# A change to a kernel

A Trainium2 kernel in raw Bass. Each change is traced through the code before it is run; then its result is given, and at the end why.

## The inputs

From the reference program:

~~~python
kernel_name = 'mk_seq_postln_d2_jaxref_r8_da7a6e'
~~~

The reference program's inputs, by name, type and shape:

~~~text
L0_attn_x: float32 [2, 2048, 128]
L0_attn_ln_g: float32 [128]
L0_attn_ln_b: float32 [128]
L0_attn_f_in_w: float32 [512, 128]
L0_attn_f_conv_w: float32 [256, 4]
L0_attn_f_conv_b: float32 [256]
L0_attn_f_xproj_w: float32 [96, 256]
L0_attn_f_dt_w: float32 [256, 64]
L0_attn_f_dt_b: float32 [256]
L0_attn_f_Alog: float32 [256, 16]
L0_attn_f_D: float32 [256]
L0_attn_f_out_w: float32 [128, 256]
L0_attn_b_in_w: float32 [512, 128]
L0_attn_b_conv_w: float32 [256, 4]
L0_attn_b_conv_b: float32 [256]
L0_attn_b_xproj_w: float32 [96, 256]
L0_attn_b_dt_w: float32 [256, 64]
L0_attn_b_dt_b: float32 [256]
L0_attn_b_Alog: float32 [256, 16]
L0_attn_b_D: float32 [256]
L0_attn_b_out_w: float32 [128, 256]
L0_ffn_router_w: float32 [128, 8]
L0_ffn_up_w: float32 [7, 128, 512]
L0_ffn_gate_w: float32 [7, 128, 512]
L0_ffn_down_w: float32 [7, 512, 128]
L0_ffn_shared_up_w: float32 [128, 512]
L0_ffn_shared_gate_w: float32 [128, 512]
L0_ffn_shared_down_w: float32 [512, 128]
L1_attn_w_qkv: float32 [128, 512]
L1_attn_b_qkv: float32 [512]
L1_attn_w_g: float32 [128, 256]
L1_attn_b_g: float32 [256]
L1_attn_w_p: float32 [256, 128]
L1_attn_b_p: float32 [128]
L1_ffn_Wr: float32 [8, 128]
L1_ffn_br: float32 [8]
L1_ffn_W1: float32 [8, 512, 128]
L1_ffn_b1: float32 [8, 512]
L1_ffn_W2: float32 [8, 128, 512]
L1_ffn_b2: float32 [8, 128]
~~~

## The kernel

This version passes the check below. Parts that the changes do not touch are left out, as marked.

~~~python
import concourse.bass as bass
from concourse import mybir
from contextlib import ExitStack
import numpy as np
F32, BF16, U32, I32 = mybir.dt.float32, mybir.dt.bfloat16, mybir.dt.uint32, mybir.dt.int32
ALU, ACT, AX = mybir.AluOpType, mybir.ActivationFunctionType, mybir.AxisListType
ds = bass.ds
P = 128
B, T, D = 2, 2048, 128
NT = B * T // P
TB = T // P
DI, NS, RK, TAPS = 256, 16, 64, 4
HALO = TAPS - 1
CH = 512
NCH = B * T // CH
HF = DI // P
FF, NE = 512, 8
FK = FF // P
ST = NT + NE - 1
GC = TB // 2
GT = NT // 2
SG = GT + NE - 1
NH, DK, DV = 8, 16, 32
EV = NH * DV
EPS = 1e-5
UNITS = 2 * NCH
# ... lines 27 to 33 stand in the diff
HQ = P // 2
SLOTS, DAS, BG = 4, 4, 2
HHS, HCS = 6, 4
LAG = 4
SPREAD = 0.7285826634011618
FACTORS = ((0.9233720474324719, 0.5983295270873473), (-0.5618955766453696, 1.062684925042419))
LN2 = 0.6931471805599453
W_U = 0
W_Z = W_U + TAPS * DI
W_X = W_Z + DI
W_DT = W_X + HF * P
W_O = W_DT + DI
W_CB = W_O + HF * D
W_DB = W_CB + HF
W_D = W_DB + HF
W_A = W_D + HF
W_N = W_A + HF * NS
RC_REV = 0
RC_RUN = RC_REV + NE
RC_MULT = RC_RUN + NE * NT
RC_ONE = RC_MULT + NT
RC_J = RC_ONE + NE
RC_RUN1 = RC_J + 2 * SG
RC_N = RC_RUN1 + NE * GT
def flat(t):
    return t.rearrange("p a c -> p (a c)")
def view(t, n, w, off=0):
    return t[:, off:off + n * w].rearrange("p (n w) -> p n w", n=n)
def by_batch(t):
    return t.rearrange("p (b c) d -> p b c d", b=B)
def build(nc, a, out):
    pe, v, act, g, sy = nc.tensor, nc.vector, nc.scalar, nc.gpsimd, nc.sync
    with ExitStack() as ctx:
        def sem(name):
            return ctx.enter_context(nc.semaphore(name))
        used = {}
        def unused(name):
            used[name] = used.get(name, 0) + 1
            return name if used[name] == 1 else f"{name}_{used[name]}"
        def sb(scope, name, shape, dt=F32):
            return scope.enter_context(nc.sbuf_tensor(unused(name), shape, dt))
        def bank(scope, name, n=1):
            return scope.enter_context(nc.psum_tensor(unused(name), [P, n * 512], F32))
        s_phase = sem("phase_done")
        phases = [0]
        def phase_end(done=(pe, v, act, g, sy)):
            phases[0] += len(done)
            for e in done:
                e.drain().then_inc(s_phase, 1)
            for e in (pe, v, act, g, sy):
                e.wait_ge(s_phase, phases[0])
        bx = sb(ctx, "residual", [P, NT, D])
        ident = sb(ctx, "ident", [P, P])
        number = sb(ctx, "number", [P, NT])
        eps = sb(ctx, "eps", [P, 1])
        rw0 = sb(ctx, "rw0", [P, 32])
        stats = sb(ctx, "stats", [P, NT, 6])
        moments = sb(ctx, "moments", [P, NT, 2])
        rstd = sb(ctx, "rstd", [P, NT])
        shift = sb(ctx, "shift", [P, NT])
        xsorted = [nc.dram_tensor(f"xsorted{layer}", (n * P, D + 1), F32, kind="Internal").ap() for layer, n in enumerate((ST, 2 * SG))]
        PADS = [(rows, first, min(first + 6 * P, n * P)) for rows, n in zip(xsorted, (ST, 2 * SG)) for first in range(0, n * P, 6 * P)]
        bcrows = nc.dram_tensor("bcrows", (UNITS, 2 * NS, CH), F32, kind="Internal").ap()
        ytoken = nc.dram_tensor("ytoken", ((NT + 2 * SG) * P, D), F32, kind="Internal").ap()
        s_x = [sem(f"x_in{k}") for k in range(4)]
        s_const, s_eps = sem("const_in"), sem("eps_and_halo_set")
        s_stats, s_mom, s_root = sem("tile_stats"), sem("moments_made"), sem("roots_made")
        s_rstd, s_shift = sem("rstd_made"), sem("shift_made")
        s_nv, s_ns, s_ng = sem("normed_by_vector"), sem("normed_by_scalar"), sem("normed_by_gpsimd")
        count = {"stats": 0, "mom": 0, "root": 0, "rstd": 0, "shift": 0, "nv": 0, "ns": 0, "ng": 0}
        def vector_stats(tiles):
            for t in tiles:
                v.bn_stats(stats[:, t, :], bx[:, t, :]).then_inc(s_stats, 1)
            count["stats"] += len(tiles)
        def vector_moments(tiles):
            v.wait_ge(s_stats, count["stats"])
            for t in tiles:
                i = v.bn_aggr(moments[:, t, :], stats[:, t, :])
            i.then_inc(s_mom, 1)
            count["mom"] += 1
# ... lines 114 to 153 left out
        def layer0_mamba():
# ... lines 155 to 173 left out
            with ExitStack() as k:
# ... lines 175 to 216 left out
                def pair_of(s):
                    return s // NS * len(PAIRS) + BY_P.index(s % NS) // 2
                def handed():
                    order = [("square", 0, f, h) for f in range(2) for h in range(HF)] + [("relu", 0, h) for h in range(HF)]
                    for s in range(STEPS):
                        m, n = s // NS, s % NS
                        if n in BY_P:
                            order += [("flow", pair_of(s), BY_P.index(n) % 2, j) for j in range(2)]
# ... lines 225 to 258 left out
                def made(by, s):
                    return s // NS * len(by) + (by.index(s % NS) if s % NS in by else len(by)) + 1
# ... lines 261 to 263 left out
                def scanned(s):
                    k = s % NS
                    return (turn["flow", pair_of(s), HF - 1, BY_P.index(k) % 2] if k in BY_P else turn["step", s, HF - 1]) + 1
                def by_vector(s):
                    return s % NS in BY_V
                def by_pe(s):
                    return s % NS in BY_P
# ... lines 271 to 277 left out
                def mamba_tensor():
# ... lines 279 to 350 left out
                    def spread_b(s):
                        m, n = s // NS, s % NS
                        if made(BY_V, s) >= 2:
                            pe.wait_ge(s_db, made(BY_V, s) - 1)
                        pe.wait_ge(s_turnk, min(turned_count(m, 2) + (1 if n - 2 > BT_AT else 0), turned_count(UNITS - 1, 2)))
                        pe.matmul(pb[:, :], sel[:, n:n + 1].broadcast_to([P, P]), crow[m % 2][:, :], start=True, stop=True).then_inc(s_b, 1)
                    def turn_b(m):
                        pe.wait_ge(s_crow, m + 1)
                        if m >= 1:
                            pe.wait_ge(s_db, before(BY_V, NS * (m - 1) + BT_AT + 2))
# ... lines 361 to 364 left out
                    def turn_dtu(m, h):
                        pe.wait_ge(s_dtu, m + 1)
                        if m >= 1:
                            pe.wait_ge(s_db, len(BY_V) * m)
# ... lines 369 to 372 left out
                    def inflow(s):
                        m, k, h = s // NS, pair_of(s), BY_P.index(s % NS) % 2
# ... lines 375 to 385 left out
                    def add_up(s):
# ... lines 387 to 393 left out
                        if n in DD_AT:
                            h, m = DD_AT.index(n), s // NS
# ... lines 396 to 439 left out
                    for s in range(STEPS):
# ... lines 441 to 443 left out
                        if s + 2 < STEPS and by_vector(s + 2):
                            spread_b(s + 2)
                        if s + 1 < STEPS and by_pe(s + 1) and n not in (10, 11):
# ... lines 447 to 464 left out
                    for s in range(STEPS - LAG, STEPS):
# ... lines 466 to 469 left out
                def mamba_scalar():
# ... lines 471 to 483 left out
                    def keep_rows(m):
                        act.wait_ge(s_xp, m + 1)
                        if m >= 2:
                            act.wait_ge(s_cout, 16 * (m - 1))
                            act.wait_ge(s_b, len(BY_V) * (m - 1))
# ... lines 489 to 558 left out
                    def decays(s):
# ... lines 560 to 564 left out
                        if by_pe(s):
                            k, h = pair_of(s), BY_P.index(n) % 2
                            for j in range(2):
                                q = 4 * k + 2 * h + j
                                if q >= DAS:
                                    k0, j0 = (q - DAS) // 4, (q - DAS) % 4
                                    act.wait_ge(s_taken, turn["flow", k0, j0 // 2, j0 % 2] + 1)
                                a = W_A + h * NS + PAIRS[k % len(PAIRS)][j]
                                act.activation(da[q % DAS][:, :], dt[m % 2][:, h, :], ACT.Exp, scale=wd[m % 2][:, a:a + 1]).then_inc(s_slot, 1)
                        else:
                            for h in range(HF):
                                i = turn["step", s, h]
                                act.wait_ge(s_taken, free(i))
                                act.activation(pa[i % SLOTS][:, :], dt[m % 2][:, h, :], ACT.Exp,
                                               scale=wd[m % 2][:, W_A + h * NS + n:W_A + h * NS + n + 1]).then_inc(s_slot, 1)
                    def keep_b(m):
                        act.wait_ge(s_turned, turned_count(m, 0))
                        if m >= 2:
                            act.wait_ge(s_dg, len(PAIRS) * (m - 1))
                        act.activation(bt[m % 2][:, :, :], view(pb, 4, P)[:, :, 0:NS], ACT.Identity).then_inc(s_turnk, 1)
                    def keep_dtu(m, h):
                        act.wait_ge(s_turned, turned_count(m, 1 + h))
                        act.activation(dtut[:, :, h * P:(h + 1) * P], view(pb, 4, P), ACT.Identity).then_inc(s_turnk, 1)
                    def keep_sum(m):
                        act.wait_ge(s_ysum, NS * (m + 1))
                        if m >= 1:
                            act.wait_ge(s_yback, HF * m)
                        act.activation(yt[:, :], py[:, :], ACT.Identity).then_inc(s_yt, 1)
                    def keep_state(s):
                        if not followed(s // NS):
                            return
                        act.wait_ge(s_taken, scanned(s))
                        act.activation(st[:, s // NS % 2, s % NS, :], hh[s % HHS][:, :, CH - 1], ACT.Identity).then_inc(s_st, 1)
                    def roots(tiles, made):
                        act.wait_ge(s_mom, made)
                        t = slice(tiles.start, tiles.stop)
                        act.activation(rstd[:, t], moments[:, t, 1], ACT.Sqrt, bias=eps[:, 0:1]).then_inc(s_root, 1)
                        count["root"] += 1
                    def keep_turned(e):
                        act.wait_ge(s_xturn, e + 1)
                        act.activation(turned_to(e), turn_bank(e), ACT.Identity, bias=lnp[:, 1:2], scale=lnp[:, 0:1]).then_inc(s_xt, 1)
                    def decay_rates(i):
                        act.wait_ge(s_w[i], 48)
                        act.activation(wd[i][:, W_A:W_N], wd[i][:, W_A:W_N], ACT.Exp).then_inc(s_wset, 1)
                    def d_times_u(m):
                        if m + 1 < UNITS:
                            act.wait_ge(s_slot, slot_count(turn["relu", m + 1, HF - 1]))
                        for h in range(HF):
                            i = act.activation(rx[:, h, :], uz[m % 2][:, h, :], ACT.Identity, scale=wd[m % 2][:, W_D + h:W_D + h + 1])
                        i.then_inc(s_wset, 1)
                    def first_silu(h):
                        act.wait_ge(s_pre, h + 1)
                        i = act.activation(uz[0][:, h, :], pre[:, h, :], ACT.Silu)
                        if h == HF - 1:
                            i.then_inc(s_uz, 1)
                    act.wait_ge(s_eps, 1)
                    act.activation(ab[:, 0, 0:1], eps[:, 0:1], ACT.Sqrt)
                    roots(range(0, 4), 1)
                    act.wait_ge(s_small, 96)
                    keep_turned(0)
                    decay_rates(0)
                    act.wait_ge(s_const, 16)
                    act.activation(ident2[:, :], ident[:, :], ACT.Identity, scale=2.0).then_inc(s_wset, 1)
                    roots(range(4, TB), 2)
                    keep_pre(0, 0)
                    first_silu(0)
                    keep_pre(0, 1)
                    first_silu(1)
                    roots(range(TB, NT), 3)
                    act.activation(ab[:, 0, 0:1], eps[:, 0:1], ACT.Sigmoid)
                    keep_rows(0)
                    first_abs(0)
                    first_abs(1)
                    sigmoid(0)
                    z_squared(0)
                    square(0, 0)
                    act.wait_ge(s_pre, 4)
                    square(0, 1)
                    relu_again(0)
                    keep_pre(1, 0)
                    keep_b(0)
                    decays(0)
# ... lines 647 to 653 stand in the diff
                            keep_b(s // NS + 1)
                        if s % NS < HF:
                            keep_dtu(s // NS, s % NS)
                        if s % NS == PAIRS[0][0] - 1:
                            decays(s + 2)
                        if s >= 2:
                            keep_state(s - 2)
                        if s == 1:
                            keep_pre(1, 1)
                        if s in (0, 2):
                            keep_turned(3 + s)
                            keep_turned(4 + s)
                        if s == 3:
                            keep_turned(7)
# ... lines 668 to 674 stand in the diff
                            if n == 1:
                                act.wait_ge(s_mom, mom0 + 6)
                                roots_to(0, pq)
                            if n == 6:
                                act.activation(xn[:, :, D], number[:, :], ACT.Identity).then_inc(s_ns, 1)
                                count["ns"] += 1
                                act.wait_ge(s_shift, shift0 + 1)
                            if 6 <= n < 12:
                                first = 4 * ORDER[n - 6]
                                scalar_normed(xn, range(first, first + 4))
                    keep_state(STEPS - 2)
                    keep_state(STEPS - 1)
                    act.wait_ge(s_mom, mom0 + 7)
                    roots_to(1, pq)
                    act.wait_ge(s_shift, shift0 + 2)
                    scalar_normed(xn, range(NT - 4, NT))
                    keep_sum(UNITS - 1)
                    collect(UNITS - 1)
                def mamba_vector():
                    def factor(m, f):
                        for h in range(HF):
                            i = turn["square", m, f, h]
                            v.wait_ge(s_slot, slot_count(i))
                            if f > 0:
                                v.wait_ge(s_taken, turn["square", m, f - 1, h] + 1)
                            v.scalar_tensor_tensor(dt[m % 2][:, h, :], pa[i % SLOTS][:, :], FACTORS[f][1],
                                                   ab[:, h, :] if f == 0 else dt[m % 2][:, h, :], ALU.add, ALU.mult).then_inc(s_taken, 1)
                    def finish(m):
                        for h in range(HF):
                            i = turn["relu", m, h]
                            v.wait_ge(s_slot, slot_count(i))
                            v.wait_ge(s_taken, turn["square", m, 1, h] + 1)
                            v.tensor_tensor(dt[m % 2][:, h, :], pa[i % SLOTS][:, :], dt[m % 2][:, h, :], ALU.add).then_inc(s_taken, 1)
                    def prep(m, n):
                        if m < UNITS:
                            if n in (10, 11):
                                factor(m, n - 10)
                            if n == 12:
                                finish(m)
                    def inflow(s):
                        m = s // NS
                        if s % NS == BY_V[0]:
                            v.wait_ge(s_dtu, m + 1)
                        v.wait_ge(s_b, made(BY_V, s))
                        if s >= HHS:
                            v.wait_ge(s_hc, s - HHS + 1)
                            v.wait_ge(s_st, kept_states(s - HHS))
                        v.tensor_tensor(hh[s % HHS][:, :, :], dtu[m % 2][:, :, :],
                                        pb[:, :].unsqueeze(1).broadcast_to([P, HF, CH]), ALU.mult).then_inc(s_db, 1)
                    def scan(s):
                        m, n = s // NS, s % NS
                        first = m // 2 % (NCH // B) == 0
                        if n == 0 and not first:
                            v.wait_ge(s_st, kept_states(NS * (m - 1) - 1))
                        if by_pe(s):
                            k, h = pair_of(s), BY_P.index(n) % 2
                            own = PAIRS[k % len(PAIRS)]
                            if h == 0 and NS * m + own[1] >= HHS:
                                v.wait_ge(s_hc, NS * m + own[1] - HHS + 1)
                                v.wait_ge(s_st, kept_states(NS * m + own[1] - HHS))
                            v.wait_ge(s_pin, 2 * k + h + 1)
                            for j, nj in enumerate(own):
                                i, q = turn["flow", k, h, j], 4 * k + 2 * h + j
                                v.wait_ge(s_slot, slot_count(i))
                                inflows = pa2[i // 2 % (SLOTS // 2)][:, j::2]
                                v.tensor_tensor_scan(hh[(NS * m + nj) % HHS][:, h, :], da[q % DAS][:, :], inflows,
                                                     0.0 if first else st[:, m % 2, nj, h:h + 1], ALU.mult, ALU.add).then_inc(s_taken, 1)
                        else:
                            if by_vector(s):
                                v.wait_ge(s_db, made(BY_V, s))
                            else:
                                v.wait_ge(s_gdb, made(BY_G, s))
                            for h in range(HF):
                                i = turn["step", s, h]
                                v.wait_ge(s_slot, slot_count(i))
                                v.tensor_tensor_scan(hh[s % HHS][:, h, :], pa[i % SLOTS][:, :], hh[s % HHS][:, h, :],
                                                     0.0 if first else st[:, m % 2, n, h:h + 1], ALU.mult, ALU.add).then_inc(s_taken, 1)
                    def gate(m):
                        if m >= 1:
                            v.wait_ge(s_op, m)
# ... lines 755 to 810 left out
                    rows(1)
                    rows(2)
                    v.wait_ge(s_small, 96)
                    keep_turned(1)
                    negated(0)
                    rows(3)
                    reciprocals(range(TB, NT), 3)
                    rows(4)
                    first_z(0)
                    taps(1)
                    first_z(1)
                    keep_turned(2)
                    factor(0, 0)
                    factor(0, 1)
                    finish(0)
                    first_dt_times_u()
                    for s in range(STEPS):
                        m, n = s // NS, s % NS
                        if s + 1 < STEPS and by_vector(s + 1):
                            inflow(s + 1)
                        scan(s)
                        if s == 6:
                            negated(1)
                        if n == 13 and m >= 1:
                            chunk_stats(m - 1)
                        if n == 14 and m >= 1 and is_second(m - 1):
                            t = tiles_of_chunk(m - 1)
                            vector_moments(range(t.start, t.stop))
                        if n == LAG + 1 and m >= 1:
                            gate(m - 1)
                        prep(m + 1, n)
                        if m == UNITS - 1:
                            if n == LAG:
                                shifts(0, pq)
                    shifts(1, pq)
                    gate(UNITS - 1)
                def mamba_gpsimd():
                    def dt_times_u(m):
                        g.wait_ge(s_taken, dt_count(m))
                        g.wait_ge(s_uz, m + 1)
                        if m >= 2:
                            g.wait_ge(s_db, len(BY_V) * (m - 1))
                            g.wait_ge(s_gdb, len(BY_G) * (m - 1))
                            g.wait_ge(s_turned, turned_count(m - 2, 2))
                        g.tensor_tensor(dtu[m % 2][:, :, :], dt[m % 2][:, :, :], uz[m % 2][:, 0:HF, :], ALU.mult).then_inc(s_dtu, 1)
                    def inflow(s):
                        m, i = s // NS, BY_G.index(s % NS)
                        if i == 0:
                            g.wait_ge(s_dtu, m + 1)
                        if i % BG == 0:
                            g.wait_ge(s_bin[i // BG], 16 * len(BY_G[i:i + BG]) * (m + 1))
                        if s >= HHS:
                            g.wait_ge(s_hc, s - HHS + 1)
                            g.wait_ge(s_st, kept_states(s - HHS))
                        g.tensor_tensor(hh[s % HHS][:, :, :], dtu[m % 2][:, :, :],
                                        bs[i // BG][:, i % BG, :].unsqueeze(1).broadcast_to([P, HF, CH]), ALU.mult).then_inc(s_gdb, 1)
                    def b_diagonals(k):
                        m, own = k // len(PAIRS), PAIRS[k % len(PAIRS)]
                        if k % len(PAIRS) == 0:
                            g.wait_ge(s_turnk, turned_count(m, 0))
                        if k >= DGS:
                            g.wait_ge(s_pin, 2 * (k - DGS) + 2)
                        columns = bt[m % 2][:, :, own[0]:own[1] + 1].rearrange("p t n -> p n t")
                        g.tensor_tensor(dg[k % DGS][:, :, :, :], eye2[:, :].unsqueeze(1).unsqueeze(1).broadcast_to([P, 2, 4, HQ]),
                                        columns.unsqueeze(3).broadcast_to([P, 2, 4, HQ]), ALU.mult).then_inc(s_dg, 1)
                    def times_c(s):
                        g.wait_ge(s_taken, scanned(s))
                        j = s // CG
                        if s % CG == 0:
                            g.wait_ge(s_cin[j % 2], 16 * (j // 2 + 1))
                        if s >= HCS:
                            g.wait_ge(s_ysum, s - HCS + 1)
                        g.tensor_tensor(hc[s % HCS][:, :, :], hh[s % HHS][:, :, :], cs[j % 2][:, s % CG, :].unsqueeze(1).broadcast_to([P, HF, CH]),
                                        ALU.mult).then_inc(s_hc, 1)
                    g.wait_ge(s_rstd, 3)
                    for e in (5, 6, 7):
                        for kt, t in enumerate(tiles_of_turn(e)):
                            g.tensor_scalar(turn_rows(e)[:, kt, :], bx[:, t, :], moments[:, t, 0:1], rstd[:, t:t + 1],
                                            ALU.subtract, ALU.mult).then_inc(s_ng, 1)
                        count["ng"] += 4
# ... lines 891 to 896 stand in the diff
                        if s + 3 < STEPS and (s + 3) % NS in BY_G and s + 3 > 1:
                            inflow(s + 3)
                        for k in range(1, UNITS * len(PAIRS)):
                            if s == NS * (k // len(PAIRS)) + PAIRS[k % len(PAIRS)][0] - 7:
                                b_diagonals(k)
                        times_c(s)
                        if n == 12 and m + 1 < UNITS:
                            dt_times_u(m + 1)
                def mamba_sync():
                    for q, t in enumerate((slice(0, 4), slice(4, TB), slice(TB, TB + 8), slice(TB + 8, NT))):
                        sy.dma_start(bx[:, t, :], a["x"][:, t, :]).then_inc(s_x[q], 16)
                        if q == 0:
                            sy.dma_start(ident[:, :], a["ident"]).then_inc(s_const, 16)
                        if q < 2:
                            weights, in_u = conv[q]
                            sy.dma_start(weights[:, :, :], a["conv_w"][:, q, :]).then_inc(s_w[q], 16)
                            sy.dma_start(in_u, a["in_u"][:, q, :]).then_inc(s_w[q], 16)
                            sy.dma_start(wd[q][:, W_Z:W_N], a["mamba_w"][:, q, :]).then_inc(s_w[q], 16)
                        if q == 0:
                            sy.dma_start(lnp[:, :], a["lnp"]).then_inc(s_small, 16)
                            sy.dma_start(keep[:, :], a["keep"]).then_inc(s_small, 16)
                            sy.dma_start(sel[:, :], a["sel"]).then_inc(s_small, 16)
                            sy.dma_start(number[:, :], a["number"]).then_inc(s_small, 16)
                            sy.dma_start(rw0[:, :], a["rw0"]).then_inc(s_small, 16)
                            sy.dma_start(eye2[:, :], a["eye2"]).then_inc(s_small, 16)
                    def rows_out(m):
                        sy.wait_ge(s_crow, m + 1)
                        sy.dma_start(bcrows[m], crow[m % 2][0:2 * NS, :]).then_inc(s_cout, 16)
                    def c_in(j):
                        m, r = j // (NS // CG), j % (NS // CG)
                        if r == 0:
                            sy.wait_ge(s_cout, 16 * (m + 1))
                        if j >= 2:
                            sy.wait_ge(s_hc, CG * (j - 1))
                        sy.dma_start(cs[j % 2][:, :, :], bcrows[m][NS + r * CG:NS + (r + 1) * CG, :].partition_broadcast(P)).then_inc(s_cin[j % 2], 16)
                    def b_in(m, r, part=slice(0, BG)):
                        own = BY_G[r * BG:(r + 1) * BG]
                        if r == 0:
                            sy.wait_ge(s_cout, 16 * (m + 1))
                        if m >= 1:
                            sy.wait_ge(s_gdb, made(BY_G, (m - 1) * NS + own[-1]))
                        for i, n in list(enumerate(own))[part]:
                            sy.dma_start(bs[r][:, i, :], bcrows[m][n, :].partition_broadcast(P)).then_inc(s_bin[r], 16)
                    rows_out(0)
                    b_in(0, 0)
                    c_in(0)
                    for m in range(UNITS):
                        if m >= 1:
                            rows, first, end = PADS[m - 1]
                            sy.dma_start(rows[first:end, :], a["pads"][first:end, :]).then_inc(s_pads, 16)
                        c_in(4 * m + 1)
                        c_in(4 * m + 2)
                        if m + 1 < UNITS:
                            rows_out(m + 1)
                            b_in(m + 1, 0)
                        c_in(4 * m + 3)
                        if m + 1 < UNITS:
                            c_in(4 * m + 4)
                mamba_tensor()
                mamba_sync()
                mamba_scalar()
                mamba_vector()
                mamba_gpsimd()
                phase_end()
        s_rt, s_re = sem("router_in"), sem("experts_in")
        s_shared = sem("shared_w_in")
        s_xsort, s_scat, s_ret = sem("sorted_in"), sem("scattered"), sem("returned")
        s_back = [sem(f"back_in{i}") for i in range(4)]
        s_back0 = sem("first_back_in")
        s_gturn, s_gxt = sem("x4_turned"), sem("x4_kept")
        s_glog, s_lt, s_lg = sem("logits_made_and_turned"), sem("turned_logits_kept"), sem("logits_kept")
        s_route, s_exps, s_hot, s_rank = sem("route_step"), sem("exps_made"), sem("hot_made"), sem("ranks_made")
        s_pos, s_expert, s_token = sem("positions_made"), sem("experts_known"), sem("tokens_known")
        s_sug, s_ssg, s_sht, s_sdn, s_sadd = (sem("shared_up_gate"), sem("shared_silu"), sem("shared_hidden"),
                                              sem("shared_down"), sem("shared_added"))
        s_tx, s_txt, s_ug, s_sg = sem("xs_turned"), sem("xs_kept"), sem("up_gate"), sem("silu_made")
        s_wup, s_wgate = sem("up_weights_kept"), sem("gate_weights_kept")
        s_ht, s_yo, s_ys = sem("hidden_made"), sem("y_made"), sem("y_kept")
        s_zero = sem("pad_zeroed")
        routed = {"route": 0}
# ... lines 977 to 987 left out
                before = sb(k, "before", [P, P], BF16)
# ... lines 989 to 1412 left out
        def layer1(rot, held, s_tab, s_rot, s_centre, xn, ysort0, factor2):
# ... lines 1414 to 1437 left out
            with ExitStack() as k:
# ... lines 1439 to 1473 left out
                before, every = sb(k, "before", [P, P], BF16), sb(k, "every", [P, P], BF16)
# ... lines 1475 to 1501 left out
                def ahead(c):
# ... lines 1503 to 1505 left out
                def spreads(c):
                    return sum((1 <= t <= TB) + (ahead(t) is not None) + (behind(t) is not None) for t in range(c + 1))
# ... lines 1508 to 1653 left out
                def turn_xs(j):
                    if j in HALVES:
                        h = HALVES.index(j)
# ... lines 1657 to 2053 left out
                def retention_vector():
# ... lines 2055 to 2097 left out
                    def inverse(c):
                        if c >= 1:
                            v.wait_ge(s_lr, c)
                        for chunk, s_made, at in ((ahead(c), s_imo, 0), (behind(c), s_omo, B)):
# ... lines 2102 to 2114 left out
                    def in_shift(c):
# ... lines 2116 to 2118 left out
                        v.scalar_tensor_tensor(ish[c % 2][:, :], means[:, :, ahead(c)], -1.0, lr[:, c, 0:B], ALU.mult, ALU.mult).then_inc(s_ish, 1)
# ... lines 2120 to 2459 left out
~~~

## The check

Each version is built for the chip and then run in the instruction-level simulator with its race detector on. The run must end, and the outputs must be finite and agree with the reference within bounds. A version can fail by a data race, a semaphore race, a deadlock, NaN or inf, wrong values, a read of memory that it has not written, or a refusal by the build. The simulator fills memory that was never written with NaN and refuses most reads of bytes that still belong to an earlier tile.

## Change 1, to the kernel above

~~~diff
--- before.py
+++ after.py
@@ -27,7 +27,7 @@
 STEPS = UNITS * NS
 CG = 4
 BY_G = (0, 1)
-BY_V = (4, 5, 6, 9, 10, 13)
+BY_V = (6, 9, 10, 13, 14, 15)
 BY_P = tuple(n for n in range(NS) if n not in BY_G + BY_V)
 PAIRS = tuple(BY_P[i:i + 2] for i in range(0, len(BY_P), 2))
 DGS = 3
@@ -647,7 +647,7 @@
                     for s in range(STEPS):
                         if s % NS == LAG and s >= NS:
                             keep_sum(s // NS - 1)
-                        ahead = s + 1 < STEPS and by_pe(s + 1) and BY_P.index((s + 1) % NS) % 2 and (s + 1) % NS < 10
+                        ahead = s + 1 < STEPS and by_pe(s + 1) and BY_P.index((s + 1) % NS) % 2 and (s + 1) % NS in (3, 8)
                         if s + 1 < STEPS and not ahead:
                             decays(s + 1)
                         if s % NS == BT_AT + 1 and s // NS + 1 < UNITS:
@@ -668,7 +668,7 @@
                         if s == 4:
                             decay_rates(1)
                         prep(s // NS + 1, s % NS)
-                        if s % NS == PAIRS[1][0] - 1:
+                        if s % NS == PAIRS[2][0] - 1:
                             decays(s + 2)
                         if s // NS == UNITS - 1:
                             n = s % NS
@@ -891,6 +891,7 @@
                     g.wait_ge(s_small, 96)
                     inflow(0)
                     b_diagonals(0)
+                    b_diagonals(1)
                     inflow(1)
                     for s in range(STEPS):
                         m, n = s // NS, s % NS
~~~

### Trace

1. The diff, hunk by hunk.
 - `BY_V` becomes (6, 9, 10, 13, 14, 15). `BY_P` becomes (2,3,4,5,7,8,11,12) and `PAIRS` becomes (2,3),(4,5),(7,8),(11,12). Steps 4 and 5 go to PE inflow, 14 and 15 to vector inflow. This touches `pb`, `pa`, `pa2`, `da`, `dg`, `hh` and their counts.
 - `ahead` now tests membership in (3, 8).
 - The second early `decays(s + 2)` keys on `PAIRS[2][0] - 1`.
 - `b_diagonals(1)` is added before the gpsimd loop.

2. Are ACT decays issued once each, in order? Odd positions of `BY_P` are 3, 5, 8, 12, so `ahead` skips 3 and 8. `PAIRS[0][0]-1` = 1 issues `decays(3)` and `PAIRS[2][0]-1` = 6 issues `decays(8)`. Steps 5 and 12 come from `decays(s + 1)`. The order is 2,3,4,5,6,7,8,..., each once.

3. Is every diagonal built once? The loop places k at 16m + `PAIRS[k%4][0]` - 7: k=4m at 16m-5, 4m+1 at 16m-3, 4m+2 at 16m, 4m+3 at 16m+4. For k=1 that is -3, never reached, and the added call supplies it. k=2 comes at s=0 and k=3 at s=4. For the last unit m=7, k=28 comes at 107 and k=31 at 116. None is missing or doubled, and k ascends.

4. Can `dg` be overwritten, or the wait hang? k=1 and k=2 use fresh slots of three. k=3 waits `s_pin` 2, which is pair 0, steps 2 and 3, against gpsimd at s=4. k=4 at s=11 waits for pair 1 (4), k=5 at s=13 for pair 2 (6), and k=6 at s=16 for pair 3 (8). All precede in the unit. `bt` for k=1 is covered, since k=0 on the same engine waited `turned_count(0, 0)`. At the next unit k=5 follows k=4, which waited for `keep_b(1)`. `keep_b(m)` waits `s_dg` 4(m-1), all readers of that half. Closed.

5. `da` has four slots, q = 4k+2h+j. `decays(4)` takes q=4,5 and waits for pair 0, h=0, taken at scan(2). `decays(5)` waits for scan(3), and `decays(8)` at s=6 waits for scan(5). `decays(3)` of the next unit waits for scan(12). Each awaited scan is earlier. No cycle shows.

6. `hh` has six slots. Pair (4,5) at scan(4) waits `s_hc` 16m+5-6+1 = 16m, so `times_c(16m-1)`, and kept state 16m-1. ACT issues `keep_state(16m-1)` at s=16m+1, before it reaches step 4's dependants. In unit 0, 5 < 6 skips the wait rightly. Vector `inflow(15)` at iteration 14 waits for `times_c(9)`. `scanned` takes h=1 of a pair, so `times_c(4)` waits until scan(5). Closed.

7. `pa` and `pa2`: each step or flow half takes two consecutive places, as do the squares and relu per group of two, so `i // 2` still pairs evenly. The middle of `handed`, lines 225 to 258, is left out. The relative order of steps 10 to 13 and the squares is not altered by the changed sets.

8. `pb` is shared by `spread_b`, `turn_b` and `turn_dtu`. `spread_b(14)` and `spread_b(15)` come at PE iterations 12 and 13, waiting for earlier `s_db` by `made(BY_V, s) - 1`. For n=15 that is 6m+5. `spread_b(6)` of the next unit waits 6(m+1), and `turn_dtu(m, h)` waits `len(BY_V) * m`, now including vector `inflow(16m-1)` at vector iteration 16m-2. Could `turn_dtu` be queued before `spread_b(15)`, giving a hang? Its call is left out. `dt_times_u(m+1)` is issued at gpsimd n=12, and ACT keeps its result at n=0 and 1 of the next unit, which suits a call after iteration 13.

9. `turn_b` waits `before(BY_V, NS*(m-1)+BT_AT+2)`. `BT_AT` is left out. A value inside the old gap between 10 and 13, such as 9, leaves steps 13, 14 and 15 after the turn, with the extra `s_turnk` count from `n - 2 > BT_AT`. No printed line breaks this.

10. Other readers: `crow` reuse waits `len(BY_V)*(m-1)` on `s_b`, still 6 per unit, and `dtu` reuse waits the same count on `s_db`. `s_db` totals are unchanged as both sets have six members. Vector `inflow` waits `s_dtu` when `s % NS == BY_V[0]`, now 6, the unit's first vector inflow. Steps 4 and 5 instead read `dtut` through PE, after pair 0 has already used it. PE's `n not in (10, 11)` still concerns inflow of 11 and 12.

11. No fault is found. The riskiest access is the `pb` reuse by the spreads for 14 and 15 around `turn_dtu`, closed on the data side by `pe.wait_ge(s_db, len(BY_V) * m)`. Its queue position and `BT_AT` remain unseen. The forecast is a pass.

Verdict before the run: it passes the check (chance of passing: 75 in 100).

### Result

The version passed the check.

## Why change 1 passed

A near version read memory that it had not written, or went out of bounds:

~~~text
RuntimeError: Attempt to read data for sbuf tensor dg1 (id: 57) accessed memory that's uninitialized
~~~

From that version to this one:

~~~diff
--- before.py
+++ after.py
@@ -892,4 +892,5 @@
                     inflow(0)
                     b_diagonals(0)
+                    b_diagonals(1)
                     inflow(1)
                     for s in range(STEPS):
~~~

The change moves the second pair of each unit from (7,8) to (4,5). The gpsimd loop builds a diagonal only where `s == NS * (k // len(PAIRS)) + PAIRS[k % len(PAIRS)][0] - 7`. For k=1 that was 7 - 7 = 0 in the kernel before the change, so the loop reached it. It is now 4 - 7 = -3, which `for s in range(STEPS)` never takes. The added `b_diagonals(1)` before the loop writes `dg[1]` and keeps `s_dg` counting in pair order.

The near version differs by that line alone, and its read of uninitialized `dg1` shows what it prevents. The reader is likely the tensor engine's inflow for pair 1; the message names no instruction and those lines are left out. Without the call, k=2 at s=0 would be the second `s_dg` increment, so a count of two would not mean that pair 1 was built (likely; the tensor engine's wait is not printed).

The added call finds its inputs ready: `b_diagonals(0)`, just ahead of it, waits for `turned_count(0, 0)`, and k=1 is below `DGS`, so no `s_pin` wait applies. Later units meet k=4m+1 at 16m - 3, inside the loop.

The deciding rule comes from the code: every k needs a trip, or a call before the loop. The message confirms it.

The trace in hindsight. The forecast was right. Step 3 decided it: k=1 falls at -3, "never reached, and the added call supplies it", the fault that the near version shows.

Step 3 is also false in "the last unit m=7, k=28 comes at 107 and k=31 at 116". `NCH` is 4096 // 512 = 8 and `UNITS` is 16, so the last unit is m=15: k=60 comes at 235 and k=63 at 244. Its conclusion stands. Step 9 also offers 9 as a value between 10 and 13, which it is not; with `BT_AT` at 9 it is the `BT_AT+2` of the wait, 11, that falls in that gap.

Steps 7, 8 and 9 rested on left-out lines: the middle of `handed`, the call of `turn_dtu`, and `BT_AT`. The pass settles these for the check, not for the chip. Step 11 named the `pb` reuse as the riskiest access; the near version broke at `dg1`.

To carry over. When a change to a schedule table moves a step earlier, evaluate each trigger of the form "step minus lead" for the first unit; one that turns negative is never reached in the loop and must be issued another way, such as a call before the loop.
